# A change to a kernel

A Trainium2 kernel in raw Bass. Each change is traced through the code before it is run; then its result is given, and at the end why.

## The inputs

From the reference program:

~~~python
kernel_name = 'mk_vit_tower_d1_tok_img768_r4_38cf2f'
~~~

The reference program's inputs, by name, type and shape:

~~~text
x: float32 [64, 3, 84, 84]
L0_tok_a1_n1g: float32 [147]
L0_tok_a1_n1b: float32 [147]
L0_tok_a1_kqvw: float32 [147, 192]
L0_tok_a1_kqvb: float32 [192]
L0_tok_a1_projw: float32 [64, 64]
L0_tok_a1_projb: float32 [64]
L0_tok_a1_n2g: float32 [64]
L0_tok_a1_n2b: float32 [64]
L0_tok_a1_w1: float32 [64, 64]
L0_tok_a1_b1: float32 [64]
L0_tok_a1_w2: float32 [64, 64]
L0_tok_a1_b2: float32 [64]
L0_tok_a1_w: float32 [32, 64]
L0_tok_a2_n1g: float32 [576]
L0_tok_a2_n1b: float32 [576]
L0_tok_a2_kqvw: float32 [576, 192]
L0_tok_a2_kqvb: float32 [192]
L0_tok_a2_projw: float32 [64, 64]
L0_tok_a2_projb: float32 [64]
L0_tok_a2_n2g: float32 [64]
L0_tok_a2_n2b: float32 [64]
L0_tok_a2_w1: float32 [64, 64]
L0_tok_a2_b1: float32 [64]
L0_tok_a2_w2: float32 [64, 64]
L0_tok_a2_b2: float32 [64]
L0_tok_a2_w: float32 [32, 64]
L0_tok_proj_w: float32 [576, 192]
L0_tok_proj_b: float32 [192]
L0_attn_qkv_w: float32 [576, 192]
L0_attn_qkv_b: float32 [576]
L0_attn_proj_w: float32 [192, 192]
L0_attn_proj_b: float32 [192]
L0_attn_temperature: float32 [1]
L0_ffn_W_qkv: float32 [576, 192]
L0_ffn_b_qkv: float32 [576]
L0_ffn_W_gate: float32 [8, 192]
L0_ffn_b_gate: float32 [8]
L0_ffn_A: float32 [8, 16, 192]
L0_ffn_B_lora: float32 [8, 576, 16]
L0_ffn_W_proj: float32 [192, 192]
L0_ffn_b_proj: float32 [192]
~~~

## The kernel

This version passes the check below. Parts that the changes do not touch are left out, as marked.

~~~python
from contextlib import ExitStack
import numpy as np
import concourse.bass as bass
from concourse import mybir
F32 = mybir.dt.float32
ALU = mybir.AluOpType
ACT = mybir.ActivationFunctionType
AX_X = mybir.AxisListType.X
P = 128
B = 64
EMB, M = 64, 32
C3 = 3 * EMB
# ... lines 13 to 22 left out
NTAP = 5
TAPS = [((0, 0), (1, 0)), ((0, 1), (1, 1)), ((0, 2), (1, 2)), ((2, 0), (2, 1)), ((2, 2),)]
# ... lines 25 to 27 left out
D = 192
HEADS, HD = 12, 16
# ... lines 30 to 32 left out
HALF = D // 2
NEXP, RANK, TOP_K, ALPHA = 8, 16, 2, 32
# ... lines 35 to 41 left out
def performer_sizes():
# ... lines 43 to 45 left out
    one.nk = 2
    one.kp = 2 * PIX
# ... lines 48 to 53 left out
    one.columns = T1
# ... lines 55 to 57 left out
    two.nk = NTAP
    two.kp = P
# ... lines 60 to 65 left out
    two.columns = NCH * T2
    return one, two
def build(nc, a, out):
    with ExitStack() as ctx:
        def sb(name, shape):
            return ctx.enter_context(nc.sbuf_tensor(name, shape, F32))
        def sem(name):
            return ctx.enter_context(nc.semaphore(name))
        def sems(prefix, names):
            return {n: sem(prefix + n) for n in names.split()}
        psum = ctx.enter_context(nc.psum_tensor("psum", [P, 8, 512], F32))
        ident = sb("ident", [P, P])
        blockmean = sb("blockmean", [P, P])
        ones_sq = sb("ones_sq", [P, P])
        neg_half = sb("neg_half", [P, 2 * NCH])
        ln_m = sb("ln_m", [P, 1])
        scratch = sb("scratch", [P, 1])
        const_in = sem("const_in")
        const_set = sem("const_set")
        y_mem = sb("y_mem", [P, B // 2 * NCH * 2 * EMB])
        late = sb("late", [P, B // 2 * MAP1])
        y1_all = late[:, :].rearrange("p (n x) -> p n x", x=MAP1)
        y_out1 = y_mem[:, :].rearrange("p (n c i e) -> p n c i e", c=NCH, i=2, e=EMB)
        y_pair = y_mem[:, :].rearrange("p (n c e) -> p n c e", c=NCH, e=2 * EMB)
        n2 = B * EMB
        y_out2 = y_mem[:, 0:n2].rearrange("p (n c e) -> p n c e", c=NCH, e=EMB)
        y2_all = y_mem[:, n2:n2 + NG * GI // 2 * MAP2].rearrange("p (n x) -> p n x", x=MAP2)
        zeroed = sem("zeroed")
        def carver(mem, start=0):
            at = [start]
            def tile(rows, *dims):
                n = int(np.prod(dims))
                v = mem[0:rows, at[0]:at[0] + n]
                at[0] += n
                assert at[0] <= mem.shape[1], (at[0], mem.shape)
                if len(dims) == 1:
                    return v
                names = "abc"[:len(dims)]
                return v.rearrange(f"p ({' '.join(names)}) -> p {' '.join(names)}",
                                   **{m: d for m, d in zip(names, dims)})
            return tile
        early_tile = carver(y_mem)
        one, two = performer_sizes()
        for st in (one, two):
            n = st.name + "_"
            st.wraw = early_tile(st.kp, st.nk, C3)
            st.wcat_all = sb(n + "wcat", [P, st.nk, SQ + 1])
            st.wcat = st.wcat_all[0:st.kp, :, :]
            st.gcol = sb(n + "gcol", [st.kp, st.nk])
            st.bcol = sb(n + "bcol", [st.kp, st.nk])
            st.inv = sb(n + "inv", [st.kp, st.nk])
            st.ninv = sb(n + "ninv", [st.kp, st.nk])
            st.kqvb = sb(n + "kqvb", [P, C3])
            st.bias = sb(n + "bias", [P, MEAN])
            st.pjb = sb(n + "pjb", [P, EMB])
            st.paug = sb(n + "paug", [EMB + 1, EMB + 1])
            st.wT = sb(n + "wT", [EMB, M])
            st.w1 = sb(n + "w1", [P, P])
            st.w1c = sb(n + "w1c", [P, P])
            st.w2 = sb(n + "w2", [P, P])
            st.cols = sb(n + "cols", [P, 4])
            st.b1c = sb(n + "b1c", [P, 1])
            st.w_in = sem(n + "w_in")
        sq_weights = sb("sq_weights", [P, 2])
        channels = sb("channels", [2 * PIX, 2 * BLK * BLK])
        w = sems("w_", "scaled summed centered wide biased bias_set turned turned_copied folded "
                       "folded_copied mlp_scaled mlp_summed mlp_set")
        x_made = sems("x_", "act dve zero")
        k = sems("k_", "xsq chan taps main stat square_mean var var_eps rstd z kqsq xd arg e vb kvq kvq_copied "
                       "mp mp_copied yp den rec yn y")
        m = sems("m_", "sq sum1 sum2 square_mean var var_eps rstd yn tr tr_copied w1 gelu w2 out")
        m_in = [sem(f"m_in{i}") for i in range(2)]
        x_in = [sem(f"x_in{i}") for i in range(2)]
        one.w0, two.w0 = 0, 1
        one.t0, two.t0 = 0, one.nk + 1
        one.k0, two.k0 = 1, 1 + one.units
# ... lines 142 to 148 stand in the diff
        z = [sb(f"z{i}", [P, NCH, MEAN]) for i in range(2)]
        e = [sb(f"e{i}", [P, NCH, 2, M]) for i in range(2)]
        vb = [sb(f"vb{i}", [P, NCH, EMB]) for i in range(2)]
        kqsq = sb("kqsq", [P, NCH, 2, EMB])
        xd = sb("xd", [P, NCH, 2])
        arg = sb("arg", [P, NCH, 2, M])
        stat = sb("stat", [P, NCH, 2])
        sqm = sb("sqm", [P, 2 * NCH])
        var = sb("var", [P, 2 * NCH])
        var_eps = sb("var_eps", [P, NCH])
        rstd = sb("rstd", [P, NCH])
        var_eps_m = [sb(f"var_eps_m{i}", [P, 2 * NCH]) for i in range(2)]
        rstd_m = [sb(f"rstd_m{i}", [P, 2 * NCH]) for i in range(2)]
        kv = sb("kv", [EMB + 1, NCH, M])
        qT = sb("qT", [M, NCH * NT1])
        mp = sb("mp", [M, NCH, EMB + 1])
        den = sb("den", [P, NCH])
        rec = sb("rec", [P, NCH])
        yn = sb("yn", [P, NCH, EMB])
        sum1 = sb("sum1", [P, 2 * NCH])
        sum2 = sb("sum2", [P, 2 * NCH])
        square_tile = carver(xsqbuf)
        ysq = [square_tile(P, 2 * NCH, EMB) for _ in range(2)]
        ynm = [square_tile(P, NCH, P) for _ in range(2)]
        z_flat = [z_[:, :, :].rearrange("p c e -> p (c e)") for z_ in z]
        ynT = [z_[:, 0:NCH * P] for z_ in z_flat]
        yres = [z_[:, NCH * P:2 * NCH * P].rearrange("p (c e) -> p c e", e=P) for z_ in z_flat]
        gel = tapsum
        X1 = [x[0:2 * PIX, 0:GRID * S1] for x in xbuf]
        X1sum = [x[2 * PIX:P, 0:GRID * S1] for x in xbuf]
        X1q = xsqbuf[0:2 * PIX, 0:GRID * S1]
        def patches(st, x, c, kk):
            if st.stage == 1:
                return x[:, NT1 * c + S1 * kk:NT1 * c + S1 * kk + NT1]
            at = (c * NTAP + kk) * T2
            return x[0:krows(st, kk), at:at + T2]
        def krows(st, kk):
            return P if st.stage == 1 else EMB * len(TAPS[kk])
        late_tile = carver(late)
        tail_tile = carver(y_mem, n2 + NG * GI // 2 * MAP2)
        pw = tail_tile(P, NTAP, D)
        pb = tail_tile(P, D)
        wqkv, wproj = [], []
        for i in range(2):
            old_input = carver(xbuf[i])
            wqkv.append(old_input(HALF + 1, 2, 3 * D))
            wproj.append(old_input(3 * HD + 1, TRI, D))
        wrout = tail_tile(HALF + 1, 2, NEXP + P)
        blora = tail_tile(P, 3 * D)
        qscale = sb("qscale", [HALF, 4])
        kmask = sb("kmask", [HALF, 6])
        vmask = tail_tile(GT, D)
        thrice = tail_tile(GT, GI, GT)
        t_in = sem("t_in")
        clipped = sem("clipped")
        scale_set = sem("scale_set")
        blocks_set = sem("blocks_set")
        g_tile = late_tile(P, NTAP, 2 * GT)
        h_in = late_tile(GT, D)
        fronts, backs = [], []
        for i in range(2):
            fr = Part()
            fr.att = i
            fr.h = [late_tile(GT, D) for _ in range(2)]
            fr.bn = late_tile(GT, 6)
            fr.mv = late_tile(GT, 2)
            fr.veps = late_tile(GT, 1)
            fr.r = late_tile(GT, 1)
            fr.hn = late_tile(GT, D)
            fr.hnT = late_tile(HALF + 1, 2, GT)
# ... lines 219 to 258 left out
        t = sems("t_", "g hp h h0 top8 keep em rt lg l8 rep found sel lm le lr lw lw2 aw at aT")
# ... lines 260 to 264 left out
        def before(j, par, back):
            return j + (par - back) // 2, (par - back) % 2
# ... lines 267 to 300 left out
        def _(sp):
# ... lines 302 to 311 left out
            for st in (one, two):
                sp.dma_start(st.wraw, a[st.name + "_w"]).then_inc(st.w_in, 16)
                for dst, src in ((st.gcol, "g"), (st.bcol, "b"), (st.inv, "inv"), (st.ninv, "ninv"),
                                 (st.kqvb, "kqvb"), (st.pjb, "pjb"), (st.paug, "paug"), (st.wT, "wT"),
                                 (st.w1, "w1"), (st.w2, "w2"), (st.cols, "cols")):
                    sp.dma_start(dst[:, :], a[st.name + "_" + src]).then_inc(st.w_in, 16)
# ... lines 318 to 357 left out
        def pool_back(pool, st, j, par):
# ... lines 359 to 361 left out
            if st.stage == 1:
                dst = y_out1[0:st.nt, bass.ds(j, 1), :, par, :]
            else:
                dst = y_out2[0:st.nt, bass.ds(n, 1), :, :]
            nc.gpsimd.tensor_tensor(dst.rearrange("p o c e -> p (o c) e"), yn[0:st.nt, :, :],
                                    vb[par][0:st.nt, :, :], ALU.add).then_inc(k["y"], 1)
        def pool_performer(pool, st):
            def period(j, par, live=lambda back: True):
                if live(0):
                    pool_rstd(pool, st, j, par, 0)
                if live(1):
                    pool_residual(pool, st, *before(j, par, 1))
# ... lines 374 to 387 left out
        def _(pool):
            for tile, value in ((ones_sq, 1.0), (neg_half, -0.5), (ln_m, -0.5 * float(np.log(M))),
# ... lines 390 to 441 left out
            def period(j, par, live):
                g = [before(j, par, back) for back in range(DEPTH)]
# ... lines 444 to 464 left out
        def gather_ops(copy, dst, src, sides, i):
            for kk, taps in enumerate(TAPS):
                for upper, (kh, kw) in enumerate(taps):
                    end = 2 * sides - 1
                    last = copy(dst(EMB * upper, kk),
                                src[EMB * i:EMB * i + EMB, :, kh:kh + end:2, kw:kw + end:2])
            return last
        def gather_x(eng, copy, done, j, par, i):
# ... lines 473 to 476 left out
            x = xbuf[par][:, :].rearrange("p (n i k r c) -> p n i k r c", i=2, k=NTAP, c=S2, n=2)
# ... lines 478 to 497 left out
        def act_kvq(act, st, j, par):
# ... lines 499 to 502 left out
            nc.scalar.activation(kv[:, 0:nkv, :], psum[0:EMB + 1, 4, 0:nkv * M].rearrange(
                "p (c m) -> p c m", m=M), ACT.Copy)
            nc.scalar.activation(qT[:, 0:NCH * st.nt], psum[0:M, 5, 0:NCH * st.nt], ACT.Copy
                                 ).then_inc(k["kvq_copied"], 1)
        def act_mp(act, st, j, par):
            n = nth(j, par)
            nkv = 1 if st.shared_kv else NCH
            act.wait_ge(k["mp"], n + (st.k0 + 1))
            nc.scalar.activation(mp[:, 0:nkv, :], psum[0:M, 4, P:P + nkv * (EMB + 1)].rearrange(
                "p (c m) -> p c m", m=EMB + 1), ACT.Copy).then_inc(k["mp_copied"], 1)
        def act_channels(act, st, j, par):
            if st.stage == 1:
                n = nth(j, par)
                act.wait_ge(k["chan"], n + (st.k0 + 1))
                if not peeled(j):
                    act.wait_ge(k["main"], NCH * (n + (st.k0 - 1)))
                nc.scalar.activation(X1sum[par], psum[0:2 * BLK * BLK, 7, 0:GRID * S1], ACT.Copy).then_inc(k["taps"], 1)
        def act_copy(dst, src):
            return nc.scalar.activation(dst, src, ACT.Copy)
        def act_patches(act, st, j, par):
            if st.stage == 2:
                gather_x(act, act_copy, x_made["act"], j, par, 0)
                n = nth(j, par)
                act.wait_ge(x_made["act"], n + 1)
                act.wait_ge(x_made["dve"], n + 1)
                act.wait_ge(x_made["zero"], 1)
                act.wait_ge(k["taps"], n + st.k0)
                nc.scalar.activation(xsqbuf[:, :], xbuf[par][:, :], ACT.Square).then_inc(k["xsq"], 1)
            else:
                n = nth(j, par)
                act.wait_ge(x_in[par], j * 16 + 16)
                act.wait_ge(k["chan"], n + st.k0)
                nc.scalar.activation(X1q, X1[par], ACT.Square).then_inc(k["xsq"], 1)
        def act_performer(act, st):
            act_patches(act, st, 0, 0)
            act_channels(act, st, 0, 0)
            def period(j, par, live):
                if live(-1) and st.stage == 2:
                    act_patches(act, st, *before(j, par, -1))
                if live(2):
                    act_kvq(act, st, j - 1, par)
                if live(1):
                    act_squares(act, st, *before(j, par, 1))
                if live(-1) and st.stage == 1:
                    act_patches(act, st, *before(j, par, -1))
                if live(2):
                    act_mp(act, st, j - 1, par)
                if live(-1):
                    act_channels(act, st, *before(j, par, -1))
                if live(1):
                    act_exp(act, st, *before(j, par, 1))
            periods(act, st.units, 3, period)
        def act_square(act, st, j, par):
            n = nth(j, par)
            if not peeled(j):
                act.wait_ge(m["sum2"], n + (st.m0 - 1))
            nc.scalar.activation(ysq[par][0:st.nt, :, :], mlp_rows(st, j, par).rearrange(
                "p c (i e) -> p (c i) e", i=2), ACT.Square).then_inc(m["sq"], 1)
        def act_turned(act, st, j, par):
            n = nth(j, par)
            act.wait_ge(m["tr"], n + (st.m0 + 1))
            nc.scalar.activation(ynT[par][:, 0:st.columns], psum[:, par, 0:st.columns], ACT.Copy
                                 ).then_inc(m["tr_copied"], 1)
        def act_gelu(act, st, j, par):
            n = nth(j, par)
            if not peeled(j):
                act.wait_ge(m["w2"], n + (st.m0 - 1))
            act.wait_ge(m["w1"], n + (st.m0 + 1))
            nc.scalar.activation(gel[par][:, 0:st.columns], psum[:, 2 + par, 0:st.columns], ACT.Gelu,
                                 bias=st.b1c[:, 0:1]).then_inc(m["gelu"], 1)
# ... lines 573 to 581 stand in the diff
                    act_turned(act, st, *before(j, par, 1))
            periods(act, st.mlp_units, MLP_DEPTH, period)
        @block.scalar
        def _(act):
            act.wait_ge(const_set, 1)
            act_performer(act, one)
            act_mlp(act, one)
            act.wait_ge(m["out"], two.m0)
            act_performer(act, two)
            act_mlp(act, two)
            act.wait_ge(scale_set, 1)
            act.wait_ge(blocks_set, 1)
            act.wait_ge(m["out"], two.m0 + two.mlp_units)
            def gather(j):
                for i in range(2):
                    last = gather_g(act_copy, j, i)
                last.then_inc(t["g"], 1)
            def keep_h(g):
                act.wait_ge(t["h"], nth(*g) + 1)
                if not peeled(g[0]):
                    act.wait_ge(backs[0].sems["h"], nth(*g) - 1)
                nc.scalar.activation(fronts[0].h[g[1]], h_in, ACT.Copy).then_inc(t["h0"], 1)
            def turned_h(fr, g):
                act.wait_ge(fr.sems["tr"], nth(*g) + 1)
                nc.scalar.activation(fr.hnT[0:HALF, :, :], psum[0:HALF, fr.narrow, 0:2 * GT].rearrange(
                    "p (u t) -> p u t", u=2), ACT.Copy).then_inc(fr.sems["hnT"], 1)
            def queries_keys(fr, g):
                act.wait_ge(fr.sems["qk"], nth(*g) + 1)
                blocks = bass.AP(fr.qx.tensor, fr.qx.offset, [list(fr.qx.ap[0]), [GI * GT, 2],
                                                              [GT + T3, GI], [1, T3]])
                nc.scalar.activation(blocks, psum[0:HALF, fr.narrow, 0:2 * GT].rearrange(
                    "p (u i t) -> p u i t", u=2, i=GI), ACT.Copy, scale=qscale[:, 2 + fr.att:3 + fr.att])
                nc.scalar.activation(fr.kT, psum[0:HALF, fr.narrow, 2 * GT:4 * GT].rearrange(
                    "p (u t) -> p u t", u=2), ACT.Copy).then_inc(fr.sems["kT"], 1)
            def values(fr, g):
                act.wait_ge(fr.sems["v"], nth(*g) + 1)
                nc.scalar.activation(fr.vt, psum[0:GT, fr.wide, 0:D], ACT.Copy).then_inc(fr.sems["vt"], 1)
            def scores(fr, g):
                act.wait_ge(fr.sems["s"], nth(*g) + 1)
                nc.scalar.activation(fr.s[g[1]], psum[0:GT, fr.narrow, 0:HEADS * T3].rearrange(
                    "p (h t) -> p h t", h=HEADS), ACT.Copy).then_inc(fr.sems["scores"], 1)
            def router_exp(g):
                act.wait_ge(t["lm"], nth(*g) + 1)
                nc.scalar.activation(le, lm, ACT.Exp).then_inc(t["le"], 1)
            def turned_factors(g):
                act.wait_ge(t["at"], nth(*g) + 1)
                nc.scalar.activation(aT, psum[:, fronts[1].narrow, 0:GT], ACT.Copy).then_inc(t["aT"], 1)
            def exponentials(bk, g):
                act.wait_ge(bk.sems["sub"], nth(*g) + 1)
                if bk.att == 0:
                    act.wait_ge(t["keep"], nth(*g) + 1)
                nc.scalar.activation(bk.s2, bk.s1, ACT.Exp).then_inc(bk.sems["exp"], 1)
            def turned_p(bk, g):
                act.wait_ge(bk.sems["pt"], nth(*g) + 1)
                nc.scalar.activation(bk.pT, psum[0:GT, bk.bank, 0:TRI * GT], ACT.Copy).then_inc(bk.sems["pT"], 1)
            def outputs(bk, g):
                act.wait_ge(bk.sems["o"], nth(*g) + 1)
                nc.scalar.activation(bk.oT[0:3 * HD, :], psum[0:3 * HD, bk.bank, 0:TRI * GT], ACT.Copy
                                     ).then_inc(bk.sems["oT"], 1)
            def period(j, par, live):
                g = [before(j, par, back) for back in range(DEPTH)]
                if live(1):
                    keep_h(g[1])
                if live(4):
                    exponentials(backs[1], g[4])
                if live(1):
                    queries_keys(fronts[0], g[1])
                    values(fronts[0], g[1])
                if live(3):
                    turned_h(fronts[1], g[3])
                if par == 0 and live(0):
                    if not peeled(j):
                        act.wait_ge(t["hp"], nth(*g[0]))
                    gather(j)
                if live(3):
                    router_exp(g[3])
                if live(4):
                    turned_p(backs[1], g[4])
                if live(1):
                    scores(fronts[0], g[1])
                if live(4):
                    outputs(backs[1], g[4])
                if live(3):
                    turned_factors(g[3])
                if live(2):
                    exponentials(backs[0], g[2])
                if live(3):
                    queries_keys(fronts[1], g[3])
                    values(fronts[1], g[3])
                if live(2):
                    turned_p(backs[0], g[2])
                if live(2):
                    outputs(backs[0], g[2])
                if live(0):
                    turned_h(fronts[0], g[0])
                if live(3):
                    scores(fronts[1], g[3])
# ... lines 679 to 684 stand in the diff
            if st.stage == 1:
                dve.wait_ge(const_in, 64)
                nc.vector.tensor_copy(st.wcat_all[:, :, SQ], sq_weights[:, :])
            for c in range(st.nk):
                last = nc.vector.tensor_scalar(st.wcat[:, c, 0:C3], st.wraw[:, c, :], st.gcol[:, c:c + 1], None, ALU.mult)
                last = nc.vector.tensor_scalar(wide[0:st.kp, c, :], ones_sq[0:st.kp, :], st.bcol[:, c:c + 1], None, ALU.mult)
                last = nc.vector.tensor_copy(st.wcat[:, c, MEAN:MEAN + 1], st.inv[:, c:c + 1])
            last.then_inc(w["scaled"], 1)
            dve.wait_ge(w["summed"], c0)
            dve.wait_ge(w["scaled"], c0)
            for c in range(st.nk):
                last = nc.vector.scalar_tensor_tensor(out=st.wcat[:, c, 0:C3], in0=psum[0:st.kp, 0, 0:C3],
                                                      scalar=st.ninv[:, c:c + 1], in1=st.wcat[:, c, 0:C3],
                                                      op0=ALU.mult, op1=ALU.add)
            last.then_inc(w["centered"], 1)
            dve.wait_ge(w["biased"], c0)
# ... lines 701 to 713 stand in the diff
            nc.vector.tensor_tensor(st.w1c[:, :], st.w1c[:, :], psum[:, 0, 0:P], ALU.subtract)
            nc.vector.tensor_tensor(st.b1c[:, :], psum[:, 1, 0:1], st.cols[:, 2:3], ALU.add).then_inc(w["mlp_set"], 1)
        def dve_var(dve, st, j, par, half):
            n = nth(j, par)
            c = n * 2 + (2 * st.k0 + half + 1)
            nt = st.nt
            two_chunks = slice(2 * half, 2 * half + 2)
            dve.wait_ge(k["main"], NCH * n + (NCH * st.k0 + 2 * half + 2))
            nc.vector.tensor_copy(stat[0:nt, two_chunks, :], psum[0:nt, two_chunks, MEAN:SQ + 1]).then_inc(k["stat"], 1)
            dve.wait_ge(k["stat"], c)
            nc.vector.tensor_tensor(sqm[0:nt, two_chunks], stat[0:nt, two_chunks, 0], stat[0:nt, two_chunks, 0], ALU.mult
                                    ).then_inc(k["square_mean"], 1)
            dve.wait_ge(k["square_mean"], c)
            nc.vector.tensor_tensor(var[0:nt, two_chunks], stat[0:nt, two_chunks, 1], sqm[0:nt, two_chunks], ALU.subtract
                                    ).then_inc(k["var"], 1)
            dve.wait_ge(k["var"], c)
            nc.vector.tensor_scalar(var_eps[0:nt, two_chunks], var[0:nt, two_chunks], 0.0, EPS, ALU.max, ALU.add
                                    ).then_inc(k["var_eps"], 1)
        def dve_z(dve, st, j, par, half):
            n = nth(j, par)
            nt = st.nt
            if not peeled(j):
                dve.wait_ge(k["kvq"], n + (st.k0 - 1))
                dve.wait_ge(k["vb"], n + (st.k0 - 1))
            dve.wait_ge(k["rstd"], n * 2 + (2 * st.k0 + half + 1))
            for i in (2 * half, 2 * half + 1):
                nc.vector.scalar_tensor_tensor(out=z[par][0:nt, i, :], in0=psum[0:nt, i, 0:MEAN],
                                               scalar=rstd[0:nt, i:i + 1], in1=st.bias[0:nt, :],
                                               op0=ALU.mult, op1=ALU.add).then_inc(k["z"], 1)
        def dve_taps(dve, st, j, par):
            if st.stage == 1:
                return
            n = nth(j, par)
            dve.wait_ge(k["xsq"], n + (st.k0 + 1))
            if not peeled(j):
                dve.wait_ge(k["main"], NCH * (n + (st.k0 - 1)))
            nc.vector.tensor_reduce(
                tapsum[par][:, 0:NCH * T2].rearrange("p (c t) -> p c t", c=NCH),
                xsqbuf[:, :].rearrange("p (c k t) -> p c t k", c=NCH, k=NTAP), AX_X, ALU.add).then_inc(k["taps"], 1)
        def dve_xd(dve, st, j, par):
            n = nth(j, par)
            c = n + (st.k0 + 1)
            nt = st.nt
            dve.wait_ge(k["kqsq"], c)
            nc.vector.tensor_reduce(xd[0:nt, :, :], kqsq[0:nt, :, :, :], AX_X, ALU.add).then_inc(k["xd"], 1)
        def dve_arg(dve, st, j, par):
            n = nth(j, par)
            c = n + (st.k0 + 1)
            nt = st.nt
            dve.wait_ge(k["xd"], c)
            dve.wait_ge(k["e"], n + st.k0)
            nc.vector.scalar_tensor_tensor(out=arg[0:nt, :, :, :],
                                           in0=xd[0:nt, :, :].unsqueeze(3).broadcast_to([nt, NCH, 2, M]),
                                           scalar=-0.5, in1=z[par][0:nt, :, WK:WK + 2 * M].rearrange(
                                               "p c (s m) -> p c s m", s=2),
                                           op0=ALU.mult, op1=ALU.add).then_inc(k["arg"], 1)
        def dve_back(dve, st, j, par):
            n = nth(j, par)
            c = n + (st.k0 + 1)
            nt = st.nt
            yp = psum[0:nt, 6, 0:NCH * (EMB + 1)].rearrange("p (c e) -> p c e", c=NCH)
            dve.wait_ge(k["yp"], c)
            nc.vector.tensor_scalar(den[0:nt, :], yp[:, :, EMB], 1e-8, None, ALU.add).then_inc(k["den"], 1)
            dve.wait_ge(k["den"], c)
            nc.vector.reciprocal(rec[0:nt, :], den[0:nt, :]).then_inc(k["rec"], 1)
            dve.wait_ge(k["rec"], c)
            dve.wait_ge(k["y"], n + st.k0)
            nc.vector.tensor_tensor(yn[0:nt, :, :], yp[:, :, 0:EMB],
                                    rec[0:nt, :].unsqueeze(2).broadcast_to([nt, NCH, EMB]), ALU.mult
# ... lines 783 to 786 left out
        def dve_performer(dve, st):
            dve_gather(dve, st, 0, 0)
            dve_taps(dve, st, 0, 0)
            def period(j, par, live):
                if live(-1):
                    dve_gather(dve, st, *before(j, par, -1))
                if live(0):
                    dve_var(dve, st, j, par, 0)
                if live(1):
                    dve_xd(dve, st, *before(j, par, 1))
                if live(0):
                    dve_z(dve, st, j, par, 0)
                if live(-1):
                    dve_taps(dve, st, *before(j, par, -1))
                if live(1):
                    dve_arg(dve, st, *before(j, par, 1))
# ... lines 803 to 809 left out
        def dve_sums(dve, st, j, par):
# ... lines 811 to 813 left out
            rows = mlp_rows(st, j, par).rearrange("p c (i e) -> p (c i) e", i=2)
            nc.vector.tensor_reduce(sum1[0:nt, :], rows, AX_X, ALU.add).then_inc(m["sum1"], 1)
# ... lines 816 to 837 left out
        def dve_out(dve, st, j, par):
            n = nth(j, par)
            dve.wait_ge(m["w2"], n + (st.m0 + 1))
            src = psum[:, 4 + par, 0:st.columns]
            if st.stage == 1:
                dst = y1_all[:, bass.ds(n, 1), :].rearrange("p o (r c) -> p (o r) c", c=PAD1)[:, 1:1 + S1, 1:1 + S1]
                src = src.rearrange("p (r c) -> p r c", c=S1)
            else:
                dst = y2_all[:, bass.ds(n * NCH, NCH), :].rearrange("p n (r c) -> p n r c", c=PAD2
                                                                    )[:, :, 1:1 + S2, 1:1 + S2]
                src = src.rearrange("p (n r c) -> p n r c", n=NCH, c=S2)
            nc.vector.tensor_scalar(dst, src, st.cols[:, 3:4], None, ALU.add).then_inc(m["out"], 1)
        def dve_mlp(dve, st):
            dve.wait_ge(k["y"], st.k0 + st.units)
            def period(j, par, live):
                if live(0):
                    dve_sums(dve, st, j, par)
                if live(1):
                    dve_scaled(dve, st, *before(j, par, 1))
                if live(3):
                    dve_out(dve, st, *before(j, par, 3))
            periods(dve, st.mlp_units, MLP_DEPTH, period)
        @block.vector
        def _(dve):
# ... lines 862 to 868 left out
            for x in xbuf:
                last = nc.vector.memset(x[EMB:P, :].rearrange("p (c k t) -> p c k t", c=NCH, k=NTAP)[:, :, NTAP - 1, :], 0.0)
# ... lines 871 to 978 left out
                nc.vector.reciprocal(bk.rs, bk.sm).then_inc(bk.sems["rs"], 1)
            def residual(g):
                c = nth(*g) + 1
                dve.wait_ge(backs[0].sems["pj"], c)
                dve.wait_ge(t["h0"], c)
                if not peeled(g[0]):
                    dve.wait_ge(res_ready[g[1]], g[0])
                nc.vector.tensor_tensor(fronts[1].h[g[1]], fronts[0].h[g[1]], psum[0:GT, backs[0].bank, 0:D], ALU.add
                                        ).then_inc(backs[0].sems["h"], 1)
            def result(g):
                dve.wait_ge(backs[1].sems["pj"], nth(*g) + 1)
                dve.wait_ge(res_out[g[1]], g[0] * 16 + 16)
                nc.vector.tensor_tensor(res[g[1]], fronts[1].h[g[1]], psum[0:GT, backs[1].bank, 0:D], ALU.add
                                        ).then_inc(res_ready[g[1]], 1)
            def period(j, par, live):
                g = [before(j, par, back) for back in range(DEPTH)]
                if live(3):
                    norm(fronts[1], g[3])
                if live(2):
                    tops(g[2], 0)
                if live(4):
                    largest(g[4])
                if live(3):
                    normed(fronts[1], g[3])
                if live(2):
                    without(g[2], 0)
                if live(4):
                    row_sums(backs[1], g[4])
                if live(2):
                    tops(g[2], 1)
                if live(1):
                    spread_values(fronts[0], g[1])
                if live(3):
                    choose(g[3])
                if live(2):
                    without(g[2], 1)
                if live(3):
                    weigh(g[3])
                if live(2):
                    tops(g[2], 2)
                    kept(g[2])
                if live(0):
                    new_h(g[0])
                    norm(fronts[0], g[0])
                if live(2):
                    row_sums(backs[0], g[2])
                if live(4):
                    result(g[4])
                if live(3):
                    spread_values(fronts[1], g[3])
                if live(0):
                    normed(fronts[0], g[0])
                if live(2):
                    residual(g[2])
            periods(dve, NG, DEPTH, period)
        def pe_prepare(pe, st):
            c0 = st.w0 + 1
            pe.wait_ge(w["scaled"], c0)
            if st.w0:
                pe.wait_ge(w["mlp_set"], st.w0)
            for c in range(st.nk):
                last = nc.tensor.matmul(psum[:, 0, 0:C3], ones_sq[0:st.kp, :], st.wcat[:, c, 0:C3],
                                        start=(c == 0), stop=(c == st.nk - 1))
            last.then_inc(w["summed"], 1)
            for c in range(st.nk):
                last = nc.tensor.matmul(psum[:, 1, 0:C3], wide[0:st.kp, c, :], st.wraw[:, c, :],
                                        start=(c == 0), stop=(c == st.nk - 1))
            last.then_inc(w["biased"], 1)
            pe.wait_ge(w["centered"], c0)
# ... lines 1048 to 1065 stand in the diff
            nc.tensor.matmul(psum[:, 1, 0:1], st.w1[:, :], st.cols[:, 1:2], start=True, stop=True
                             ).then_inc(w["mlp_summed"], 1)
        def pe_main(pe, st, j, par, c):
            n = nth(j, par)
            if c == 0:
                pe.wait_ge(k["taps"], n + (st.k0 + 1))
            pe.wait_ge(k["z"], NCH * (n + (st.k0 - 1)) + (c + 1))
            for kk in range(st.nk):
                rows = krows(st, kk)
                columns = SQ + 1 if st.stage == 1 else MEAN + 1
                last = nc.tensor.matmul(psum[0:st.nt, c, 0:columns], patches(st, xbuf[par], c, kk),
                                        st.wcat_all[0:rows, kk, 0:columns], start=(kk == 0), stop=(kk == st.nk - 1))
            if st.stage == 1:
                last.then_inc(k["main"], 1)
                return
            nc.tensor.matmul(psum[0:st.nt, c, SQ:SQ + 1], tapsum[par][0:st.kp, st.nt * c:st.nt * c + st.nt],
                             st.inv[:, 0:1], start=True, stop=True).then_inc(k["main"], 1)
        def pe_channels(pe, st, j, par):
            if st.stage == 2:
                return
            n = nth(j, par)
            pe.wait_ge(k["xsq"], n + (st.k0 + 1))
            nc.tensor.matmul(psum[0:2 * BLK * BLK, 7, 0:GRID * S1], channels[:, :], X1q,
                             start=True, stop=True).then_inc(k["chan"], 1)
        def pe_kvq(pe, st, j, par):
            n = nth(j, par)
            pe.wait_ge(k["e"], n + (st.k0 + 1))
            pe.wait_ge(k["mp_copied"], n + st.k0)
            for c in range(NCH):
                rows = st.real[c]
                kc = 0 if st.shared_kv else c
                nc.tensor.matmul(psum[0:EMB + 1, 4, M * kc:M * kc + M], z[par][0:rows, c, V0:ONE + 1],
                                 e[par][0:rows, c, 0, :], start=(c == 0 or not st.shared_kv),
                                 stop=(c == NCH - 1 or not st.shared_kv))
            for c in range(NCH):
                last = nc.tensor.transpose(psum[0:M, 5, st.nt * c:st.nt * c + st.nt], e[par][0:st.nt, c, 1, :],
                                           ident[0:st.nt, 0:st.nt])
            last.then_inc(k["kvq"], 1)
        def pe_mp(pe, st, j, par):
            n = nth(j, par)
            pe.wait_ge(k["kvq_copied"], n + (st.k0 + 1))
            for c in range(1 if st.shared_kv else NCH):
                last = nc.tensor.matmul(psum[0:M, 4, P + (EMB + 1) * c:P + (EMB + 1) * (c + 1)], kv[:, c, :],
                                        st.paug[:, :], start=True, stop=True)
            last.then_inc(k["mp"], 1)
        def pe_y(pe, st, j, par):
            n = nth(j, par)
            pe.wait_ge(k["mp_copied"], n + (st.k0 + 1))
            pe.wait_ge(k["yn"], n + st.k0)
            for c in range(NCH):
                last = nc.tensor.matmul(psum[0:st.nt, 6, (EMB + 1) * c:(EMB + 1) * (c + 1)],
                                        qT[:, st.nt * c:st.nt * c + st.nt], mp[:, 0 if st.shared_kv else c, :],
                                        start=True, stop=True)
            last.then_inc(k["yp"], 1)
        def pe_performer(pe, st):
            pe_channels(pe, st, 0, 0)
            def period(j, par, live):
                for c in range(NCH):
                    if live(0):
                        pe_main(pe, st, j, par, c)
                    if live(2) and c == 0:
                        pe_kvq(pe, st, j - 1, par)
                    if live(2) and c == 1:
                        pe_mp(pe, st, j - 1, par)
                    if live(-1) and c == 2:
                        pe_channels(pe, st, *before(j, par, -1))
                    if live(2) and c == 2:
                        pe_y(pe, st, j - 1, par)
            periods(pe, st.units, 3, period)
        def pe_turn(pe, st, j, par):
            n = nth(j, par)
            pe.wait_ge(m["yn"], n + (st.m0 + 1))
            at = 0
            for c in range(NCH):
                rows = st.real[c]
                last = nc.tensor.transpose(psum[:, par, at:at + rows], ynm[par][0:rows, c, :], ident[0:rows, 0:rows])
                at += rows
            last.then_inc(m["tr"], 1)
        def pe_w1(pe, st, j, par):
            n = nth(j, par)
            pe.wait_ge(m["tr_copied"], n + (st.m0 + 1))
            nc.tensor.matmul(psum[:, 2 + par, 0:st.columns], st.w1c[:, :], ynT[par][:, 0:st.columns],
                             start=True, stop=True).then_inc(m["w1"], 1)
        def pe_w2(pe, st, j, par):
# ... lines 1150 to 1154 left out
            nc.tensor.matmul(psum[:, 4 + par, 0:st.columns], st.w2[:, :], gel[par][:, 0:st.columns],
                             start=True, stop=False)
            at = 0
            for c in range(NCH):
                rows = st.real[c]
                last = nc.tensor.matmul(psum[:, 4 + par, at:at + rows], yres[par][0:rows, c, :],
                                        ident[0:rows, 0:rows], start=False, stop=(c == NCH - 1))
                at += rows
            last.then_inc(m["w2"], 1)
        def pe_mlp(pe, st):
            def period(j, par, live):
                if live(3):
                    pe_w2(pe, st, *before(j, par, 3))
                if live(2):
                    pe_w1(pe, st, *before(j, par, 2))
                if live(1):
                    pe_turn(pe, st, *before(j, par, 1))
            periods(pe, st.mlp_units, MLP_DEPTH, period)
        @block.tensor
        def _(pe):
# ... lines 1175 to 1178 left out
            pe.wait_ge(w["folded_copied"], one.nk + two.nk + 2)
# ... lines 1180 to 1186 left out
            def project(g):
                pe.wait_ge(t["g"], g[0] + 1)
                for kk in range(NTAP):
                    rows = EMB * len(TAPS[kk])
                    last = nc.tensor.matmul(psum[0:GT, in_bank, 0:D], g_tile[0:rows, kk, GT * g[1]:GT * g[1] + GT],
                                            pw[0:rows, kk, :], start=(kk == 0), stop=(kk == NTAP - 1))
# ... lines 1193 to 1201 left out
            def route(g):
                fr = fronts[1]
                pe.wait_ge(fr.sems["hnT"], nth(*g) + 1)
                dst = psum[0:GT, fr.wide, D:D + NEXP + P]
                nc.tensor.matmul(dst, fr.hnT[:, 0, :], wrout[:, 0, :], start=True, stop=False)
                nc.tensor.matmul(dst, fr.hnT[0:HALF, 1, :], wrout[0:HALF, 1, :], start=False, stop=True
                                 ).then_inc(t["rt"], 1)
            def turn_factors(g):
                pe.wait_ge(t["aw"], nth(*g) + 1)
                nc.tensor.transpose(psum[:, fronts[1].narrow, 0:GT], aw, ident[0:GT, 0:GT]).then_inc(t["at"], 1)
            def queries_keys_values(fr, g):
# ... lines 1213 to 1216 left out
                for part in range(4):
                    dst = psum[0:HALF, fr.narrow, GT * part:GT * part + GT]
                    cols = slice(HALF * part, HALF * part + HALF)
                    nc.tensor.matmul(dst, w_qkv[:, 0, cols], fr.hnT[:, 0, :], start=True, stop=False)
                    last = nc.tensor.matmul(dst, w_qkv[0:HALF, 1, cols], fr.hnT[0:HALF, 1, :],
                                            start=False, stop=(fr.att == 0))
                    if fr.att == 1:
                        last = nc.tensor.matmul(dst, blora[:, cols], aT, start=False, stop=True)
                last.then_inc(fr.sems["qk"], 1)
                dst = psum[0:GT, fr.wide, 0:D]
                cols = slice(2 * D, 3 * D)
                nc.tensor.matmul(dst, fr.hnT[:, 0, :], w_qkv[:, 0, cols], start=True, stop=False)
                last = nc.tensor.matmul(dst, fr.hnT[0:HALF, 1, :], w_qkv[0:HALF, 1, cols],
                                        start=False, stop=(fr.att == 0))
                if fr.att == 1:
                    last = nc.tensor.matmul(dst, aT, blora[:, cols], start=False, stop=True)
                last.then_inc(fr.sems["v"], 1)
            def values_thrice(fr, g):
                pe.wait_ge(fr.sems["vt"], nth(*g) + 1)
                third = D * fr.att
                for i in range(GI):
                    dst = (psum[0:GT, fr.wide, D * i:D * i + D] if i < 2 else psum[0:GT, third_bank, third:third + D])
                    last = nc.tensor.matmul(dst, thrice[:, i, :], fr.vt, start=True, stop=True)
# ... lines 1240 to 1255 left out
            def attend(bk, g):
# ... lines 1257 to 1259 left out
                for tri in range(TRI):
                    for i in range(GI):
                        at = GT * tri + T3 * i
                        last = nc.tensor.matmul(psum[0:3 * HD, bk.bank, at:at + T3],
                                                fronts[bk.att].vx[g[1]][:, i, 3 * HD * tri:3 * HD * tri + 3 * HD],
                                                bk.pT[:, at:at + T3], start=True, stop=True)
                last.then_inc(bk.sems["o"], 1)
            def project_out(bk, g):
                w_proj = wproj[bk.att]
                pe.wait_ge(bk.sems["oT"], nth(*g) + 1)
                for tri in range(TRI):
                    rows = 3 * HD + 1 if tri == 0 else 3 * HD
                    last = nc.tensor.matmul(psum[0:GT, bk.bank, 0:D], bk.oT[0:rows, GT * tri:GT * tri + GT],
                                            w_proj[0:rows, tri, :], start=(tri == 0), stop=(tri == TRI - 1))
                last.then_inc(bk.sems["pj"], 1)
            def period(j, par, live):
                g = [before(j, par, back) for back in range(DEPTH)]
# ... lines 1277 to 1311 left out
def layout(inp):
# ... lines 1313 to 1327 left out
    def rows2(v):
        v = v.reshape(EMB, 3, 3, -1)
        full = np.zeros((P, NTAP, v.shape[-1]), f)
# ... lines 1331 to 1339 left out
    for name, rows, feats in (("a1", rows1, F1), ("a2", rows2, F2)):
        g = {key: np.asarray(inp[f"L0_tok_{name}_{key}"]) for key in
             ("n1g", "n1b", "kqvw", "kqvb", "projw", "projb", "n2g", "n2b", "w1", "b1", "w2", "b2", "w")}
        a[name + "_w"] = rows(g["kqvw"])
        a[name + "_g"] = rows(g["n1g"][:, None])[:, :, 0]
        a[name + "_b"] = rows(g["n1b"][:, None])[:, :, 0]
        real = rows(np.ones((feats, 1), f))[:, :, 0]
# ... lines 1347 to 1404 left out
~~~

## The check

Each version is built for the chip and then run in the instruction-level simulator with its race detector on. The run must end, and the outputs must be finite and agree with the reference within bounds. A version can fail by a data race, a semaphore race, a deadlock, NaN or inf, wrong values, a read of memory that it has not written, or a refusal by the build. The simulator fills memory that was never written with NaN and refuses most reads of bytes that still belong to an earlier tile. The race detector takes semaphore waits and drains, with what follows from them, as order. Queue order serves between TensorE's matmuls and transposes, except in the row-tile case below; on another engine it does not order a compute instruction's write after an earlier compute instruction's read, whatever the distance. It also counts as data races, when nothing orders them, two engines on one PSUM bank and 32-partition quadrant, reads included; two matmuls from different row tiles of one tiling mode into one bank and quadrant; and two Pool instructions in which different Q7 cores both read or both write the same 16 partitions, the cores being counted from each operand's start partition. A wait on an engine's compute instruction covers its earlier compute instructions. Most reads of SBUF or PSUM bytes last written under another tensor's name are refused, padding included.

## Change 1, to the kernel above

~~~diff
--- before.py
+++ after.py
@@ -142,7 +142,7 @@
         one.m0, two.m0 = 1, 1 + one.mlp_units
         one.y0, two.y0 = 0, 16 * one.mlp_units // 2
         wide = early_tile(P, NTAP, P)
-        turned = early_tile(EMB, 2, P)
+        turned = early_tile(EMB, NTAP + 1, 2 * P)
         xbuf = [sb(f"xbuf{i}", [P, NCH * NTAP * T2]) for i in range(2)]
         xsqbuf = sb("xsqbuf", [P, NCH * NTAP * T2])
         tapsum = [sb(f"tapsum{i}", [P, NCH * P]) for i in range(2)]
@@ -573,9 +573,10 @@
         def act_mlp(act, st):
             act.wait_ge(w["mlp_set"], st.w0 + 1)
             act.wait_ge(k["y"], st.k0 + st.units)
+            act_square(act, st, 0, 0)
             def period(j, par, live):
-                if live(0):
-                    act_square(act, st, j, par)
+                if live(-1):
+                    act_square(act, st, *before(j, par, -1))
                 if live(2):
                     act_gelu(act, st, *before(j, par, 2))
                 if live(1):
@@ -679,6 +680,8 @@
             periods(act, NG, DEPTH, period)
         def plain(dve):
             nc.vector.memset(scratch[0:1, 0:1], 0.0)
+        def turned_bank(c, columns):
+            return psum[0:EMB, 2 + c // 2, 2 * P * (c % 2):2 * P * (c % 2) + columns]
         def dve_prepare(dve, st):
             c0 = st.w0 + 1
             dve.wait_ge(st.w_in, 16 * 12)
@@ -701,13 +704,13 @@
             nc.vector.tensor_tensor(st.bias[:, 0:C3], psum[:, 1, 0:C3], st.kqvb[:, :], ALU.add).then_inc(w["bias_set"], 1)
             for c in range(st.nk + 1):
                 rows = st.kp if c < st.nk else P
-                step = st.t0 + c + 1
-                dve.wait_ge(w["turned"], step)
-                nc.vector.tensor_copy(turned[:, :, 0:rows], psum[0:EMB, 2, 0:2 * rows].rearrange(
-                    "p (s r) -> p s r", s=2)).then_inc(w["turned_copied"], 1)
-                dve.wait_ge(w["folded"], step)
+                dve.wait_ge(w["turned"], st.t0 + st.nk + 1)
+                nc.vector.tensor_copy(turned[:, c, 0:2 * rows], turned_bank(c, 2 * rows)).then_inc(w["turned_copied"], 1)
+            for c in range(st.nk + 1):
+                rows = st.kp if c < st.nk else P
+                dve.wait_ge(w["folded"], st.t0 + st.nk + 1)
                 dst = st.wcat[:, c, WK:WK + 2 * M] if c < st.nk else st.bias[:, WK:WK + 2 * M]
-                nc.vector.tensor_copy(dst, psum[0:rows, 3, 0:2 * M]).then_inc(w["folded_copied"], 1)
+                nc.vector.tensor_copy(dst, psum[0:rows, 5, 2 * M * c:2 * M * (c + 1)]).then_inc(w["folded_copied"], 1)
             nc.vector.tensor_scalar(st.w1c[:, :], st.w1[:, :], st.cols[:, 0:1], None, ALU.mult).then_inc(w["mlp_scaled"], 1)
             dve.wait_ge(w["mlp_summed"], c0)
             dve.wait_ge(w["mlp_scaled"], c0)
@@ -1048,18 +1051,18 @@
             pe.wait_ge(w["bias_set"], c0)
             for c in range(st.nk + 1):
                 rows = st.kp if c < st.nk else P
-                step = st.t0 + c
                 src = st.wcat[:, c, :] if c < st.nk else st.bias[:, :]
-                if step:
-                    pe.wait_ge(w["folded_copied"], step)
                 for s in range(2):
-                    last = nc.tensor.transpose(psum[0:EMB, 2, s * rows:(s + 1) * rows],
+                    last = nc.tensor.transpose(turned_bank(c, 2 * rows)[:, s * rows:(s + 1) * rows],
                                                src[:, EMB * s:EMB * s + EMB], ident[0:rows, 0:rows])
                 last.then_inc(w["turned"], 1)
-                pe.wait_ge(w["turned_copied"], step + 1)
+            for c in range(st.nk + 1):
+                rows = st.kp if c < st.nk else P
+                pe.wait_ge(w["turned_copied"], st.t0 + c + 1)
                 for s in range(2):
-                    last = nc.tensor.matmul(psum[0:rows, 3, M * s:M * s + M], turned[:, s, 0:rows], st.wT[:, :],
-                                            start=True, stop=True)
+                    at = 2 * M * c + M * s
+                    last = nc.tensor.matmul(psum[0:rows, 5, at:at + M], turned[:, c, s * rows:(s + 1) * rows],
+                                            st.wT[:, :], start=True, stop=True)
                 last.then_inc(w["folded"], 1)
             pe.wait_ge(w["mlp_scaled"], c0)
             nc.tensor.matmul(psum[:, 0, 0:P], blockmean[:, :], st.w1c[:, :], start=True, stop=True)
~~~

### Trace

1. Hunks, in order.
   - `turned` grows from `early_tile(EMB, 2, P)` to `early_tile(EMB, NTAP + 1, 2 * P)`: 1536 columns of `y_mem`, one slot per c.
   - `act_mlp`: `act_square` for unit 0 moves before the periods. Each period then squares unit n+1; this touches `ysq[par]` and m["sq"], m["sum2"].
   - New helper `turned_bank(c, columns)`: PSUM bank 2 + c//2, column 256*(c%2).
   - `dve_prepare`: one loop becomes two (all turned copies, then all folded copies from bank 5). The waits become full counts.
   - `pe_prepare`: one loop becomes two. The wait on w["folded_copied"] goes, and the matmuls write bank 5.

2. Space for `turned`. `early_tile` carves `one.wraw` 2*192 = 384, `two.wraw` 5*192 = 960, `wide` 5*128 = 640 and `turned` 6*256 = 1536, together 3520 columns, against 2240 before. With NCH = 4 (two halves of two chunks), `y_mem` has 32*4*2*64 = 16384. Could it reach `y2_all`, whose padding some engine may clear early? That begins at n2 = 64*64 = 4096, above 3520, and `tail_tile` lies higher still. No allocation grows, since `turned` is a view of `y_mem`.

3. Pool later writes y into the same columns (unit n of stage 1 covers 512n to 512n+511, so units 4 to 6 now reach `turned`). PE holds `pe.wait_ge(w["folded_copied"], one.nk + two.nk + 2)` = 9 in its own block, and both stages give 3 + 6 = 9 increments. The y's follow k["yp"] from pe_performer through DVE's `yn`. Pool's exact wait is in omitted lines, but that route is not altered.

4. Bounds in PSUM. Stage one: nk = 2, c = 0, 1 in bank 2 at 0 and 256, c = 2 in bank 3 at 0. Stage two: c = 0..5 in banks 2, 3, 4. Largest use is 256 + 256 = 512 fp32, exactly one bank. Bank 5 is used at 64c + 32s + 32, at most 384. No matmul or transpose crosses a bank.

5. Layout. PE transposes half s to `turned_bank(c, 2 * rows)[:, s * rows:(s + 1) * rows]`; DVE copies `2 * rows` columns flat into `turned[:, c, 0:2 * rows]`; PE reads `turned[:, c, s * rows:(s + 1) * rows]`. With rows = 2*PIX or 128 these agree, and every column read was written, including the last c with rows = P. The folded result goes to `2 * M * c + M * s` and is read as `2 * M * c:2 * M * (c + 1)`, the same 64 columns on the same `0:rows` partitions. Values match.

6. Accumulation flags. Each matmul in bank 5 has `start=True, stop=True`, and nothing is added on later. The PSUM page of the Trainium skill says such a start clears bits, not data, so c = 0's columns survive c = 5's start. All these matmuls read K = 64 rows from partition 0, hence one row tile.

7. Semaphores within a stage. Stage one, t0 = 0: PE issues 3 transposes pairs, turned reaches 3. DVE waits `st.t0 + st.nk + 1` = 3 for each c, then copies. Can DVE read bank 2 while PE still transposes into it? No: 3 is the last transpose pair. PE waits turned_copied 1, 2, 3 and writes bank 5 while DVE still reads banks 2 and 3: different banks. DVE waits folded 3 before its first read of bank 5, which is after PE's last write there. Stage two: t0 = 3, values 9, 4..9, 9. No cyclic wait: all transposes go first, needing only `centered` and `bias_set`.

8. Write of `dst` over `st.wcat[:, c, WK:...]` and `st.bias[:, WK:...]` after PE's transposes read columns 0 to 127 of the same tensors: the columns are disjoint, and folded ≥ t0+nk+1 comes from matmuls after those transposes on PE, so DVE's write is ordered behind the reads in any case.

9. The removed wait, `if step: pe.wait_ge(w["folded_copied"], step)`. Inside a stage it protected bank 2 and bank 3 reuse, now separate slots. Across stages: may two's first transposes hit bank 2 while DVE reads one's? PE already waited turned_copied 3 in stage one. May two's matmuls hit bank 5 while DVE copies one's folded data? `if st.w0: pe.wait_ge(w["mlp_set"], st.w0)` closes it: mlp_set increments after the folded copies on DVE. DVE overwriting `turned` in stage two follows folded 3, so PE's reads are over.

10. Banks 4 and 5 are new to preparation. Their other printed users (`pe_kvq`, `act_kvq`, `pe_w2`) follow PE's folded_copied ≥ 9, which covers DVE's last reads of bank 5; bank 4's turned reads precede these on DVE.

11. `act_square` ahead. The entry waits k["y"] for all units, so every y exists, and xsqbuf's earlier readers (PE's X1q, DVE's `dve_taps`) lie upstream of that count. m semaphores start one high, as `st.m0` = 1 shows: sum2 of unit u gives m0 + u + 1. Unit 0 and 1: peeled, no wait. Unit 2, from `before(0, 1, -1)` = (1, 0): `act.wait_ge(m["sum2"], n + (st.m0 - 1))` = m0 + 1, unit 0 summed, the reader of `ysq[0]`. A middle unit 11: m0 + 10, unit 9, same buffer. The wait is indexed by the squared unit, so moving it keeps it right. For stage two the peeled squares follow `act.wait_ge(m["out"], two.m0)`.

12. Deadlock there? In ACT's period n: square(n+1) needs sum2(n-1), which needs sq(n-1), issued two periods earlier. Next come gelu(n-2) and turned(n-1). DVE's sums(n) needs sq(n), issued in ACT's period n-1; scaled(n-1) follows and feeds tr(n-1). Every edge points backwards.

13. Last trips: with U units, period U-1 asks live(-1), which must be false, and a dynamic trip must not run past U-1. `periods` and `peeled` are in omitted lines. `act_performer` passes the same `live(-1)` and `before(j, par, -1)` through `periods`, and `act_channels` relies on `peeled` likewise, so this use is supported; MLP_DEPTH instead of 3 is the only difference and cannot be settled from print.

14. New operands are legal: DVE reads PSUM and writes SBUF fp32, with a single PSUM input; PE reads SBUF and writes PSUM. `turned_bank` is defined in `build` before the blocks call it.

15. Weighing: no fault found. The riskiest access is stage two's write to bank 5, closed by the mlp_set wait; next is ysq reuse, closed by the sum2 wait. The version is expected to pass, with the unseen loop driver as residual risk.

Verdict before the run: it passes the check (chance of passing: 88 in 100).

### Result

The version passed the check.

## Why change 1 passed

A near version failed with a data race:

~~~text
PsumBankConflict: PSUM bank conflict (core 0): DVE READ(psum) and the earlier PE WRITE(psum) both use PSUM bank 2, partitions 0-31, and nothing orders them: the earlier instruction is PE instruction #8 and engine DVE is only synchronized with PE instructions through #6.
Prior Instruction I-4283 :  PE Matmult out=[dt.float32@psum_set+1376:[[4096, 64], [1, 96]]] in=[dt.float32@ident_set:[[128, 96], [1, 96]], dt.float32@a1_wcat_set+323:[[518, 96], [1, 64]]] start_tensor_calc=True stop_tensor_calc=True is_transpose=True tile_size=(128, 64) tile_position=(0, 0)  update:S[w_turned]++1
[cut]
~~~

From that version to this one:

~~~diff
--- before.py
+++ after.py
@@ -574,7 +574,8 @@
             act.wait_ge(w["mlp_set"], st.w0 + 1)
             act.wait_ge(k["y"], st.k0 + st.units)
+            act_square(act, st, 0, 0)
             def period(j, par, live):
-                if live(0):
-                    act_square(act, st, j, par)
+                if live(-1):
+                    act_square(act, st, *before(j, par, -1))
                 if live(2):
                     act_gelu(act, st, *before(j, par, 2))
@@ -704,10 +705,9 @@
             for c in range(st.nk + 1):
                 rows = st.kp if c < st.nk else P
-                step = st.t0 + c + 1
-                dve.wait_ge(w["turned"], step)
+                dve.wait_ge(w["turned"], st.t0 + st.nk + 1)
                 nc.vector.tensor_copy(turned[:, c, 0:2 * rows], turned_bank(c, 2 * rows)).then_inc(w["turned_copied"], 1)
             for c in range(st.nk + 1):
                 rows = st.kp if c < st.nk else P
-                dve.wait_ge(w["folded"], st.t0 + c + 1)
+                dve.wait_ge(w["folded"], st.t0 + st.nk + 1)
                 dst = st.wcat[:, c, WK:WK + 2 * M] if c < st.nk else st.bias[:, WK:WK + 2 * M]
                 nc.vector.tensor_copy(dst, psum[0:rows, 5, 2 * M * c:2 * M * (c + 1)]).then_inc(w["folded_copied"], 1)
~~~

The easiest place to break was several chunks now sharing one bank. `turned_bank` puts c = 0 and c = 1 in bank 2, and PE issues all its transposes without waiting for a copy between them.

The near version let DVE start at `step = st.t0 + c + 1`, that is 1 for c = 0 in stage one. Its message names a PE transpose at psum offset 1376 = 2*512 + 256 + 96, reading `a1_wcat` at 323 = 259 + 64. That is c = 1, s = 1, with 96 rows. DVE was synchronized only through PE #6, likely the end of c = 0, while this was #8. The DVE read is therefore likely the c = 0 copy. Its columns differ, but the bank and the partitions are the same.

This version waits `dve.wait_ge(w["turned"], st.t0 + st.nk + 1)`: 3 in stage one, 9 in stage two, after the last transpose. The same full count on `w["folded"]` protects bank 5, where all folded chunks now sit; the near version's early folded wait was not reached in the message, so that pair is not run.

The rule, no two engines on one bank and quadrant unordered, comes from the message. The Trainium skill's PSUM page agrees, disjoint columns included.

The trace in hindsight. Step 7 decided it: "3 is the last transpose pair" answers exactly the near version's conflict.

Step 3 is false in "unit n of stage 1 covers 512n to 512n+511" and "units 4 to 6". The destination is indexed by j with par inside, so 512 columns hold a pair. `turned`, columns 1984 to 3519, meets pairs j = 3 to 6.

Step 13 is false in "MLP_DEPTH instead of 3 is the only difference": `st.mlp_units` replaces `st.units` too.

Step 10's list of the other printed users of banks 4 and 5 is short. `pe_mp` and `act_mp` use bank 4, and `dve_out` reads `psum[:, 4 + par, ...]`. They too come after PE's wait on `folded_copied`, so its conclusion stands.

Steps 3, 11, 12 and 13 lean on left-out lines: Pool's wait, `peeled`, the place of the sum2 increment and `periods`. The pass settles in the simulator that the moved `act_square` runs with `live(-1)` under this driver. It settles nothing about the chip.

To carry over. When a loop of write, wait, copy is split so that several chunks share a PSUM bank, check that the reader's first wait counts the last write into that bank, not just its own chunk's.
